# A change to a kernel

A Trainium2 kernel in raw Bass. Each change is traced through the code before it is run; then its result is given, and at the end why.

## The inputs

From the reference program:

~~~python
kernel_name = 'mk_gnn_ffn_d2_gnn_r16_7f3113'
~~~

The reference program's inputs, by name, type and shape:

~~~text
x: float32 [6250, 256]
src: int32 [106250]
dst: int32 [106250]
edge_attr_64: float32 [106250, 64]
L0_gnn_Wq: float32 [256, 256]
L0_gnn_bq: float32 [256]
L0_gnn_Wk: float32 [256, 256]
L0_gnn_bk: float32 [256]
L0_gnn_Wv: float32 [256, 256]
L0_gnn_bv: float32 [256]
L0_gnn_Wskip: float32 [256, 256]
L0_gnn_bskip: float32 [256]
L0_gnn_Wgate: float32 [1, 768]
L0_gnn_bgate: float32 [1]
L0_gnn_ln_w: float32 [256]
L0_gnn_ln_b: float32 [256]
L0_gnn_prelu_a: float32 []
L0_ffn_W_gat: float32 [256, 16]
L0_ffn_att_src: float32 [4, 4]
L0_ffn_att_dst: float32 [4, 4]
L0_ffn_b_gat: float32 [16]
L0_ffn_ln_gamma: float32 [16]
L0_ffn_ln_beta: float32 [16]
L0_ffn_W1: float32 [4, 256, 512]
L0_ffn_b1: float32 [4, 512]
L0_ffn_W2: float32 [4, 512, 256]
L0_ffn_b2: float32 [4, 256]
L0_ffn_edge_index: int32 [2, 65536]
L1_gnn_W: float32 [256, 256]
L1_gnn_W_e: float32 [64, 256]
L1_gnn_att_src: float32 [8, 32]
L1_gnn_att_dst: float32 [8, 32]
L1_gnn_att_edge: float32 [8, 32]
L1_gnn_bias: float32 [256]
L1_gnn_gamma: float32 [256]
L1_gnn_beta: float32 [256]
L1_ffn_Wr: float32 [256, 8]
L1_ffn_br: float32 [8]
L1_ffn_W1: float32 [8, 256, 256]
L1_ffn_b1: float32 [8, 256]
L1_ffn_g1: float32 [8, 256]
L1_ffn_be1: float32 [8, 256]
L1_ffn_m1: float32 [8, 256]
L1_ffn_v1: float32 [8, 256]
L1_ffn_W2: float32 [8, 256, 256]
L1_ffn_b2: float32 [8, 256]
L1_ffn_g2: float32 [8, 256]
L1_ffn_be2: float32 [8, 256]
L1_ffn_m2: float32 [8, 256]
L1_ffn_v2: float32 [8, 256]
L1_ffn_Wo: float32 [8, 256, 256]
L1_ffn_bo: float32 [8, 256]
~~~

## The kernel

This version passes the check below. Parts that the changes do not touch are left out, as marked.

~~~python
from contextlib import ExitStack
import numpy as np
import concourse.bass as bass
from concourse import mybir
F32 = mybir.dt.float32
BF16 = mybir.dt.bfloat16
I32 = mybir.dt.int32
ALU = mybir.AluOpType
ACT = mybir.ActivationFunctionType
AX = mybir.AxisListType.X
P = 128
N = 6250
D = 256
# ... lines 14 to 24 left out
U = 4
DEPTH = 4
# ... lines 27 to 33 left out
        self.tiles = 2 * self.pairs
# ... lines 35 to 37 left out
        self.blocks = -(-self.steps // P)
# ... lines 39 to 41 left out
GRAPH = EdgeList("g", 106250)
HOP = EdgeList("f", HOPS + NP)
R = 16
ROUNDS = GRAPH.steps // R
RS = R // 2
# ... lines 47 to 49 left out
class Tally:
    def __init__(self, eng, sem):
        self.eng, self.sem = eng, sem
        self.before, self.per, self.turn, self.here = 0, 0, 0, 0
# ... lines 54 to 60 left out
    def done(self, ins):
        self.here += 1
        ins.then_inc(self.sem, 1)
        self.eng.wait_ge(self.sem, self.before + self.per * self.turn + self.here)
class Scope:
# ... lines 66 to 69 left out
        for sem in self.sems:
            self.nc.gpsimd.sem_clear(sem)
            self.nc.release_semaphore(sem)
    def sb(self, name, shape, dt=F32):
        return self.ctx.enter_context(self.nc.sbuf_tensor(f"{self.name}_{name}", shape, dt))
    def ps(self, name, shape, dt=F32):
        return self.ctx.enter_context(self.nc.psum_tensor(f"{self.name}_{name}", shape, dt))
    def gather_sem(self, name):
        return self.nc.alloc_semaphore(f"{self.name}_{name}")
    def sem(self, name):
        self.sems.append(self.nc.alloc_semaphore(f"{self.name}_{name}"))
        return self.sems[-1]
# ... lines 82 to 93 left out
        block = ctx.enter_context(nc.Block())
# ... lines 95 to 108 left out
            dve.tensor_scalar(K["ident"][:, :], K["frow"][:, :], K["pcol"][:, 0:1], None, ALU.is_equal)
            dve.tensor_scalar(K["below"][:, :], K["frow"][:, :], K["pcol"][:, 0:1], None, ALU.is_gt)
            dve.tensor_scalar(K["minus_col"][:, :], K["pcol"][:, :], -1.0, None, ALU.mult)
# ... lines 112 to 127 left out
def stage_sort(nc, T, K, places):
    B = 8
# ... lines 130 to 132 left out
    with ExitStack() as ctx:
# ... lines 134 to 139 left out
        ident = s.sb("ident", [P, P], BF16)
# ... lines 141 to 158 left out
        pr = s.ps("pr", [P, 512])
        loaded = s.sem("loaded")
        made = s.sem("made")
        hot = s.sem("hot")
# ... lines 163 to 176 left out
        block = ctx.enter_context(nc.Block())
# ... lines 178 to 184 left out
        def _(dve):
# ... lines 186 to 191 left out
            dve.tensor_copy(ident[:, :], K["ident"][:, :]).then_inc(made, 1)
# ... lines 193 to 199 left out
            with dve.Fori(0, TURNS // 2) as i:
                for h in range(2):
                    g = 2 * i + h
                    dve.wait_ge(counted, g + 1)
                    build(h, g * B).then_inc(hot, 1)
            dve.wait_ge(all_counted, 1)
            dve.tensor_scalar(total[:, :], pr[:, 0:NT], 1.0, None, ALU.add).then_inc(total_ready, 1)
# ... lines 207 to 245 left out
        def _(pe):
# ... lines 247 to 258 left out
            with pe.Fori(0, TURNS // 2) as i:
                for h in range(2):
                    pe.wait_ge(hot, 2 * i + h + 1)
# ... lines 262 to 264 left out
            pe.matmul(pr[:, 0:NT], zeros[:, :], zeros[:, 0:NT], start=False, stop=True).then_inc(all_counted, 1)
# ... lines 266 to 322 left out
class Scatter:
    B = 8
    def __init__(self, s, places, first, last, loops=False, placed=None):
# ... lines 326 to 330 left out
        self.staged = s.sem("scatter_staged")
        self.put = [s.gather_sem("put0"), s.gather_sem("put1")]
    def pool(self, pool, T):
        of, B = self.places, self.B
# ... lines 335 to 338 left out
        with pool.Fori(0, self.turns) as i:
            for h in range(2):
# ... lines 341 to 345 left out
                pool.tensor_copy(self.pos[:, h, :], of.pos[:, bass.ds(at, B)]).then_inc(self.staged, 1)
                pool.wait_ge(self.staged, 2 * i + h + 1)
# ... lines 348 to 362 left out
        stored = s.sem("stored")
        block = ctx.enter_context(nc.Block())
# ... lines 365 to 376 left out
def stage_schedule(nc, T, K, L):
    B, W = L.blocks, L.blocks * P
    with ExitStack() as ctx:
# ... lines 380 to 398 left out
        i_row_i = s.sb("i_row_i", [1, W // 2], I32)
        j_row_i = s.sb("j_row_i", [1, W // 2], I32)
# ... lines 401 to 406 stand in the diff
        prow = s.ps("prow", [1, 2, 512])
        pt = s.ps("pt", [P, 4, 512])
# ... lines 409 to 414 left out
        got_rows = s.gather_sem("got_rows")
        rel_ready = s.sem("rel_ready")
# ... lines 417 to 422 stand in the diff
        pair_rows = T[L.name + "_dst"].rearrange("(j e) -> j e", e=2 * P)
        dst_rows = T[L.name + "_dst"].rearrange("(j e) -> j e", e=P)
# ... lines 425 to 437 left out
        def _(sp):
            sp.wait_ge(filled, 1)
            with nc.allow_non_contiguous_dma(reason="one destination of each pair of tiles"):
# ... lines 441 to 443 left out
            sp.wait_ge(rel_ready, 1)
            sp.dma_start(T[L.name + "_rel_rows"].rearrange("(b s) e -> s b e", s=P), rel[:, :, :]).then_inc(stored, 16)
# ... lines 446 to 455 stand in the diff
            dve.memset(ones[:, :], 1.0)
            dve.memset(last_i[:, :], 1 << 28).then_inc(filled, 1)
# ... lines 458 to 479 left out
            dve.tensor_scalar(j_row_i[:, :], j_row[:, :], float(L.pairs - 1), None, ALU.min)
            link.done(dve.tensor_tensor(i_of[:, :], stop[:, :], j_of[:, :], ALU.subtract))
            link.done(dve.tensor_scalar(j_of[:, :], j_of[:, :], float(L.pairs - 1), 2.0, ALU.min, ALU.mult))
# ... lines 483 to 485 left out
            dve.tensor_scalar(far[:, :], stop[:, :], float(L.real_stops) - 0.5, FAR, ALU.is_gt, ALU.mult)
            link.done(dve.tensor_scalar(i_of[:, :], i_of[:, :], float(P), None, ALU.mult))
            link.done(dve.tensor_tensor(i_of[:, :], i_of[:, :], far[:, :], ALU.add))
            dve.wait_ge(got_rows, 32 * B)
            link.done(dve.tensor_copy(val[:, :, :, :], got[:, :, :, :]))
# ... lines 491 to 496 stand in the diff
                    w = min(512, W - h * 512)
                    link.done(dve.tensor_copy(to[:, h * 512:h * 512 + w], pt[:, 2 * k + h, 0:w]))
# ... lines 499 to 519 left out
class Norm:
# ... lines 521 to 555 left out
    def scalar(self, act, K, c):
        act.wait_ge(self.var_ready, c + 1)
        act.activation(self.sd[:, :], self.mv[:, :, 1], ACT.Sqrt, bias=K["eps"][:, 0:1]).then_inc(self.sd_ready, 1)
# ... lines 559 to 572 left out
def stage_l0_project(nc, T, K, places):
    H, C = 4, 64
    V = C + 1
    WV = H * V
    with ExitStack() as ctx:
# ... lines 578 to 581 left out
        bias = s.sb("bias", [P, 4 * D])
# ... lines 583 to 589 left out
        stored = s.sem("stored")
        spilled = s.sem("spilled")
        scatter = Scatter(s, places, places.early, HOP_TILES - LATE)
        block = ctx.enter_context(nc.Block())
# ... lines 594 to 597 left out
        def _(sp):
# ... lines 599 to 602 left out
            for k, m in enumerate(names):
                sp.dma_start(w[:, k, :, :], T["L0_gnn_W" + m].rearrange("(a p) f -> p a f", p=P)).then_inc(loaded, 16)
                sp.dma_start(bias[:, k * D:(k + 1) * D], bcast_rows(T["L0_gnn_b" + m], P)).then_inc(loaded, 16)
# ... lines 606 to 622 left out
        def _(dve):
# ... lines 624 to 628 left out
            def add_bias(c, tiles):
                for t in tiles:
# ... lines 631 to 634 left out
                    dve.tensor_tensor(to, pq[:, t % 2, 3 * D:4 * D].rearrange("p (h c) -> p h c", h=H),
                                      bias[:, 3 * D:4 * D].rearrange("p (h c) -> p h c", h=H), ALU.add).then_inc(biased, 1)
# ... lines 637 to 679 left out
def stage_l0_edges(nc, T, K):
    L, H, C = GRAPH, 4, 64
    V = C + 1
    WV = H * V
    ROW = D + WV
    RH = R * H
    NT = NODE_TILES
    B4 = R // U
    NB = 12
    HB = 3
# ... lines 690 to 692 left out
    BATCHES = ROUNDS * B4
    AS = 4
    FIRST = 2 * RS + 3
    assert LOOP * B4 % NB == 0 and LOOP * B4 % HB == 0 and ROUNDS == 2 + LOOP * TIMES + 2
    with ExitStack() as ctx:
        s = Scope(nc, ctx, "b")
        src = s.sb("src", [P, L.steps], I32)
        rel = s.sb("rel", [P, L.steps])
        i_row = s.sb("i_row", [1, L.stops], I32)
        keys = s.sb("keys", [P, NT, D])
# ... lines 703 to 710 stand in the diff
        acc = s.sb("acc", [P, AS, WV])
        faded_acc = s.sb("faded_acc", [P, WV])
# ... lines 713 to 715 left out
        rel0 = s.sb("rel0", [H, ROUNDS])
# ... lines 717 to 737 left out
        drop = s.sb("drop", [H, 1])
        fade = s.sb("fade", [H, 1])
# ... lines 740 to 753 stand in the diff
        set_up = s.sem("set_up")
        early_in = s.sem("early_in")
        late_in = s.sem("late_in")
# ... lines 757 to 763 stand in the diff
        multiplied = s.sem("multiplied")
        one_ready = s.sem("one_ready")
# ... lines 766 to 783 left out
        summed = s.sem("summed")
        added = s.sem("added")
# ... lines 786 to 792 stand in the diff
        def mask_rows(p, a, b):
            return T[L.name + "_masks"][bass.ds(p * R, R), a:b].unsqueeze(1).broadcast_to((R, H, b - a))
        def load_masks(dma, p):
            dma.dma_start(early[0:RH, :], mask_rows(p, 0, EARLY)).then_inc(early_in, 16)
            dma.dma_start(late[0:RH, :], mask_rows(p, EARLY, MASK)).then_inc(late_in, 16)
            dma.dma_start(of[:, 1:1 + 2 * R], T[L.name + "_links"][bass.ds(p, 1), :].rearrange("a n -> (a n)").partition_broadcast(H)
                          ).then_inc(links_in, 16)
        @block.sync
        def _(sp):
            def store(p, q):
                half = p * (RS // 2) + q
# ... lines 804 to 811 stand in the diff
            with nc.allow_non_contiguous_dma(reason="one value of each round"):
                sp.dma_start(rel0[:, :], T[L.name + "_rel_rows"][0:L.steps, 0:1].rearrange("(p r) a -> p (r a)", r=R)[:, 0]
# ... lines 814 to 822 stand in the diff
        def _(pool):
            pool.iota(lane_i[:, :], pattern=[[0, 2]], base=0, channel_multiplier=1).then_inc(iotas, 1)
# ... lines 825 to 850 left out
        @block.scalar
        def _(act):
# ... lines 853 to 862 stand in the diff
                for u in range(U):
                    ins = act.activation(apart[:, b % 2, u, :], K["frow"][:, :], ACT.Abs, bias=rel[:, bass.ds(p * R + b * U + u, 1)])
                ins.then_inc(apart_ready, 1)
            def make_hot(p, b):
                m = p * B4 + b
                act.wait_ge(apart_ready, m + 1)
                if not isinstance(p, int) or p:
                    act.wait_ge(summed, 2 * (m - B4) + 2)
                act.activation(hot[:, b, :, :], apart[:, b % 2, :, :], ACT.Relu, scale=-1.0, bias=K["ones"][:, 0:1]).then_inc(hot_ready, 1)
            def round_(p, at, two_ahead, ahead, now_, behind):
                if ahead:
                    make_hot_t(p + 1, at + 1, 3)
                if behind:
                    make_hot(p - 1, 1)
                    make_apart(p - 1, 2)
                if two_ahead:
                    make_hot_t(p + 2, at + 2, 0)
                if behind:
                    make_hot(p - 1, 2)
                    make_apart(p - 1, 3)
                if two_ahead:
                    make_hot_t(p + 2, at + 2, 1)
                if now_:
                    act.wait_ge(drop_ready, p + 1)
                    act.activation(fade[:, :], drop[:, :], ACT.Exp, scale=SCALE).then_inc(fade_ready, 1)
                if behind:
                    make_hot(p - 1, 3)
                if now_:
                    make_apart(p, 0)
                    act.wait_ge(diff_ready, p + 1)
                    act.activation(exps[:, :], now[:, :], ACT.Exp, scale=SCALE).then_inc(exp_ready, 1)
                    make_hot(p, 0)
                    act.wait_ge(weights_out, p + 1)
                    act.activation(weight[:, :], px[:, 2 * P + 2 * R:2 * P + 2 * R + H + RH], ACT.Copy).then_inc(weights_ready, 1)
                if ahead:
                    load_masks(act, p + 1)
                if two_ahead:
                    make_hot_t(p + 2, at + 2, 2)
                if now_:
                    make_apart(p, 1)
# ... lines 903 to 912 left out
            round_(ROUNDS - 2, ROUNDS - 2, False, True, True, True)
            round_(ROUNDS - 1, ROUNDS - 1, False, False, True, True)
            round_(ROUNDS, ROUNDS, False, False, False, True)
        @block.vector
        def _(dve):
# ... lines 918 to 920 left out
            dve.memset(late[:, :], 0.0)
            link.done(dve.memset(of[:, :], -BIG))
# ... lines 923 to 931 stand in the diff
            link.done(dve.tensor_scalar(cols_i[:, :], cols_i[:, :], H - 1, None, ALU.bitwise_and))
            dve.tensor_copy(cols[:, :], cols_i[:, :])
# ... lines 934 to 938 left out
            link.done(dve.tensor_scalar(rel[:, :], rel[:, :], -1.0, None, ALU.mult))
# ... lines 940 to 976 left out
                dve.scalar_tensor_tensor(fade_mat[:, :], K["ident"][0:H, 0:H], fade[:, 0:1], K["ident"][0:H, 0:H], ALU.mult, ALU.subtract
                                         ).then_inc(fade_mat_ready, 1)
# ... lines 979 to 984 left out
            def fade_last(p):
                if not isinstance(p, int) or p:
                    dve.wait_ge(added, p * RS)
                dve.scalar_tensor_tensor(faded_acc[:, :].rearrange("p (h v) -> p h v", v=V),
                                         weight[:, 0:H].unsqueeze(2).broadcast_to((P, H, V)), 1.0,
                                         acc[:, AS - 1, :].rearrange("p (h v) -> p h v", v=V), ALU.add, ALU.mult).then_inc(faded, 1)
            def weigh(p, b, k):
# ... lines 992 to 998 stand in the diff
                else:
                    dve.wait_ge(added, g)
                if n % 2 == 0 and (not isinstance(p, int) or p or n >= AS):
# ... lines 1002 to 1008 stand in the diff
                    if behind:
                        weigh(p - 1, b, slot(at - 1, b))
                def score_of(b):
                    if ahead:
                        score(p + 1, at + 1, b, slot(at + 1, b), turn + (B4 * (at + 1) + b) // NB)
# ... lines 1014 to 1023 stand in the diff
                if behind:
                    fade_last(p - 1)
                score_of(0)
                if now_:
                    spans(p)
                weigh_of(1)
                adds(0, 1)
                weigh_of(2)
                if now_:
                    chains(p)
                score_of(1)
                adds(2, 3)
                weigh_of(3)
                if now_:
                    differences(p)
                score_of(2)
                adds(4, 5)
                score_of(3)
# ... lines 1042 to 1052 left out
            round_(ROUNDS - 2, ROUNDS - 2, 0, True, True, True, True)
            round_(ROUNDS - 1, ROUNDS - 1, 0, False, True, True, True)
            round_(ROUNDS, ROUNDS, 0, False, False, True, True)
            round_(ROUNDS + 1, ROUNDS + 1, 0, False, False, False, True)
        @block.tensor
        def _(pe):
# ... lines 1059 to 1074 stand in the diff
                if not isinstance(m, int) or m >= 2:
                    pe.wait_ge(multiplied, m - 1)
                for u in range(U):
# ... lines 1078 to 1094 stand in the diff
                if not isinstance(p, int) or p:
                    pe.wait_ge(weights_ready, p)
                pe.transpose(p_one, one[:, at % LOOP, :], K["ident"][:, :]).then_inc(one_turned, 1)
# ... lines 1098 to 1103 left out
            def turn_weights(p):
                pe.wait_ge(fade_mat_ready, p + 1)
                if not isinstance(p, int) or p:
                    pe.wait_ge(rhs_ready, B4 * p)
                pe.matmul(p_fade, first_hot[:, :], fade_mat[:, :], start=True, stop=True).then_inc(fade_out, 1)
# ... lines 1109 to 1154 stand in the diff
            with pe.Fori(0, TIMES) as i:
                for c in range(LOOP):
                    round_(LOOP * i + 2 + c, 2 + c, True, True, True, True)
            round_(ROUNDS - 2, ROUNDS - 2, False, True, True, True)
            round_(ROUNDS - 1, ROUNDS - 1, False, False, True, True)
            round_(ROUNDS, ROUNDS, False, False, False, True)
def stage_softmax(nc, T, K, L, H, scale, score):
    B, S = L.blocks, L.steps
    W = B * P
    with ExitStack() as ctx:
# ... lines 1165 to 1167 left out
        rel = s.sb("rel", [P, B, P])
# ... lines 1169 to 1200 left out
        block = ctx.enter_context(nc.Block())
# ... lines 1202 to 1345 left out
def over_tiles(ap, tiles=TPC):
# ... lines 1347 to 1352 left out
class EdgeScores:
    L, H, A = GRAPH, 8, 64
    TILES = 8
    RING = 4
    PER = 16
    HALVES = GRAPH.tiles // TILES
# ... lines 1359 to 1383 left out
    def store(self, sp, T, a, b):
        sp.wait_ge(self.edge_ready, 2 + b)
        a, b = a * self.TILES, b * self.TILES
        sp.dma_start(T[self.L.name + "_edge"][:, a:b, :], self.edge[:, a:b, :]).then_inc(self.kept, 16)
# ... lines 1388 to 1395 left out
    def load(self, act, T, n, slot):
        rows, to = T["edge_attr_64"], self.attr[:, slot, :, :]
        if not isinstance(n, int) or n < self.FULL:
            act.dma_start(to, rows[bass.ds(n * (self.TILES * P), self.TILES * P), :].rearrange("(u p) a -> p u a", p=P)
                          ).then_inc(self.attr_in[slot], 16)
            return
        at = self.FULL * self.TILES * P
# ... lines 1403 to 1405 left out
        act.dma_start(to[:, 0:whole, :], rows[at:at + whole * P, :].rearrange("(u p) a -> p u a", p=P)).then_inc(self.attr_in[slot], 16)
# ... lines 1407 to 1412 left out
    def keep(self, act, n, m):
# ... lines 1414 to 1431 left out
def stage_l0_finish(nc, T, K):
    H, W = 4, D
    V = W // H + 1
    E = EdgeScores
    with ExitStack() as ctx:
# ... lines 1437 to 1462 left out
        stored = s.sem("stored")
# ... lines 1464 to 1466 left out
        block = ctx.enter_context(nc.Block())
        def slot(buffers, c):
            return buffers[:, bass.ds(c % 2 * TPC, TPC), :]
        @block.sync
        def _(sp):
            def load(c, h):
                sp.dma_start(slot(skips, c), chunk_of(T["l0_skip"], c)).then_inc(loaded[h], 16)
                sp.dma_start(slot(x0s, c), chunk_of(T["x0"], c)).then_inc(loaded[h], 16)
# ... lines 1475 to 1495 left out
            with sp.Fori(0, CHUNKS // 2) as i:
                for h in range(2):
# ... lines 1498 to 1501 left out
                    sp.dma_start(chunk_of(T["x1"], c), slot(outs, c)).then_inc(stored, 16)
            edges.store(sp, T, 0, 6 * E.PER)
            sp.wait_ge(out_ready, CHUNKS + 1)
            sp.dma_start(chunk_of(T["x1"], CHUNKS - 1), slot(outs, CHUNKS - 1)).then_inc(stored, 16)
# ... lines 1506 to 1513 left out
        def _(dve):
# ... lines 1515 to 1519 left out
            def finish(c, h, turn):
                skip, x0, out = slot(skips, c), slot(x0s, c), slot(outs, c)
                acc = slot(accs, c).rearrange("p t (h v) -> p t h v", v=V)
# ... lines 1523 to 1554 left out
        def _(act):
            def gates(c):
                act.wait_ge(z_ready, c + 1)
                act.activation(gate[:, :], z[:, :], ACT.Sigmoid, bias=g_bias[:, 0:1]).then_inc(gate_ready, 1)
# ... lines 1559 to 1588 left out
def stage_hop_project(nc, T, K):
    H, E = 4, 4
    W = H * E
# ... lines 1592 to 1604 left out
        stored = s.sem("stored")
        block = ctx.enter_context(nc.Block())
# ... lines 1607 to 1665 left out
def stage_masks(nc, T, K, L):
    B, W = L.blocks, L.blocks * P
    with ExitStack() as ctx:
        s = Scope(nc, ctx, "k" + L.name)
        key = s.sb("key", [P, B, P])
        rel = s.sb("rel", [P, B, P])
# ... lines 1672 to 1679 left out
        keep = s.sb("keep", [1, L.stops])
# ... lines 1681 to 1687 left out
        stored = s.sem("stored")
        block = ctx.enter_context(nc.Block())
        key_rows = T[L.name + "_key_rows"]
        @block.sync
        def _(sp):
            for to, of in ((key, "_key_rows"), (rel, "_rel_rows")):
                sp.dma_start(to[:, :, :], T[L.name + of].rearrange("(b s) e -> s b e", s=P)).then_inc(loaded, 16)
            sp.dma_start(stop_i[:, :], T[L.name + "_i_row"][0:L.stops].partition_broadcast(NODE_TILES)).then_inc(stops_in, 16)
            sp.wait_ge(filled, 1)
            with nc.allow_non_contiguous_dma(reason="the first and last destination of each step"):
                for k, at in enumerate((0, P - 1)):
                    sp.dma_start(ends[:, 1 + k:1 + 2 * R:2],
                                 key_rows[0:ROUNDS * R, at:at + 1].rearrange("(p r) a -> p (r a)", r=R)).then_inc(ends_in, 16)
# ... lines 1701 to 1706 left out
            sp.dma_start(T[L.name + "_keep"].rearrange("(a s) -> a s", a=1), keep[:, :]).then_inc(stored, 16)
# ... lines 1708 to 1742 left out
def stage_l1_edges(nc, T, K, acc):
    L, H, C = GRAPH, 8, 32
    V = C + 1
    WV = H * V
    ROW = WV + H
    NT = NODE_TILES
    B4 = R // U
    SUMS = 4
    assert 3 * RS % SUMS == 0
    with ExitStack() as ctx:
        s = Scope(nc, ctx, "w")
        src = s.sb("src", [P, L.steps], I32)
        rel = s.sb("rel", [P, L.steps])
# ... lines 1756 to 1758 left out
        got = s.sb("got", [P, 3, R, ROW])
        edge = s.sb("edge", [P, L.tiles, H])
        spread = s.sb("spread", [P, B4, U * P])
# ... lines 1762 to 1764 left out
        hot = s.sb("hot", [P, 3, U, P])
        hot_t = s.sb("hot_t", [P, B4, U * P], BF16)
# ... lines 1767 to 1800 left out
        pa = s.ps("pa", [P, SUMS, 512])
# ... lines 1802 to 1807 left out
        spread_in = [s.sem(f"spread_in{b}") for b in range(B4)]
# ... lines 1809 to 1836 left out
        added = s.sem("added")
        block = ctx.enter_context(nc.Block())
        rel_flat = T[L.name + "_rel_rows"].rearrange("s e -> (s e)")
# ... lines 1840 to 1844 left out
        def tiles(found):
            return [nc.s_assert_within(x, 0, NT - 1, skip_runtime_bounds_check_because=WHY) for x in found]
# ... lines 1847 to 1899 left out
        def _(act):
            def make_hot(p, k, b):
# ... lines 1902 to 1904 left out
                act.activation(hot[:, (k * B4 + b) % 3, :, :], apart[:, k, b * U:(b + 1) * U, :], ACT.Relu, scale=-1.0,
                               bias=K["ones"][:, 0:1]).then_inc(hot_ready, 1)
# ... lines 1907 to 1910 left out
            def make_hot_t(p, b):
# ... lines 1912 to 1917 left out
                act.activation(hot_t[:, b, :], spread[:, b, :], ACT.Relu, scale=-1.0,
                               bias=K["ones"][:, 0:1]).then_inc(hot_t_ready, 1)
            def round_(p, k, ahead, now_, behind):
                def hot_of(q, b):
                    if (behind if q == -1 else now_):
                        make_hot(p + q, (k + q) % 3, b)
                def hot_t_of(b):
                    if ahead:
                        make_hot_t(p + 1, b)
                def apart_of(b):
                    if ahead:
                        make_apart(p + 1, (k + 1) % 3, b)
                hot_t_of(0)
                hot_of(-1, 1)
                hot_t_of(1)
                apart_of(0)
                hot_of(-1, 2)
                hot_t_of(2)
                if now_:
                    act.wait_ge(drop_ready, p + 1)
                    act.activation(fade[:, :], drop[:, :], ACT.Exp).then_inc(fade_ready, 1)
                apart_of(1)
                hot_t_of(3)
                hot_of(-1, 3)
                apart_of(2)
                if now_:
                    act.wait_ge(diff_ready, p + 1)
                    act.activation(exps[:, :], now[:, :], ACT.Exp).then_inc(exp_ready, 1)
                    if ahead:
                        load_masks(act, p + 1)
                hot_of(0, 0)
                apart_of(3)
# ... lines 1950 to 2022 left out
                dve.scalar_tensor_tensor(fade_mat[:, :], K["ident"][0:H, 0:H], fade[:, 0:1], K["ident"][0:H, 0:H], ALU.mult, ALU.subtract
                                         ).then_inc(fade_mat_ready, 1)
# ... lines 2025 to 2037 left out
            def add(p, k, n, tile):
                g = p * RS + n
                dve.wait_ge(summed, g + 1)
                dve.wait_ge(added, p * (RS + 1) + n + 1)
                to = acc[:, bass.ds(tile, 1), :].rearrange("p a w -> p (a w)")
                dve.tensor_tensor(to, to, pa[:, (k * RS + n) % SUMS, 0:WV], ALU.add).then_inc(added, 1)
# ... lines 2044 to 2049 left out
            def round_(p, k, turn, now_, behind, late_adds):
                one_back, two_back = (k - 1) % 3, (k - 2) % 3
                n = 2 * RS if now_ else RS if behind else 2
                skip = 0 if late_adds else 2
                found = [None] * skip + list(values(ij_row[0:1, bass.ds(p, 1), skip:n].rearrange("a p s -> a (p s)"), DVE))
                tile = [None] * skip + tiles(found[skip:min(n, RS)])
                if now_:
                    score(p, k, turn, found[RS:n])
                if behind:
                    dve.wait_ge(weights_out, p)
                    weigh(p - 1, one_back, 0)
                if late_adds:
                    add(p - 2, two_back, RS - 2, tile[0])
                    add(p - 2, two_back, RS - 1, tile[1])
                if behind:
                    fade_first(p - 1, tile[2])
                if now_:
                    spans(p)
                if behind:
                    weigh(p - 1, one_back, 1)
                    add(p - 1, one_back, 0, tile[2])
                    add(p - 1, one_back, 1, tile[3])
                if now_:
                    chains(p)
                if behind:
                    weigh(p - 1, one_back, 2)
                    add(p - 1, one_back, 2, tile[4])
                    add(p - 1, one_back, 3, tile[5])
                    weigh(p - 1, one_back, 3)
                if now_:
                    differences(p)
                if behind:
                    add(p - 1, one_back, 4, tile[6])
                    add(p - 1, one_back, 5, tile[7])
# ... lines 2084 to 2101 left out
        def _(pe):
# ... lines 2103 to 2112 left out
            def sums(p, k, b):
                pe.wait_ge(rhs_ready, p * B4 + b + 1)
                pe.wait_ge(hot_ready, p * B4 + b + 1)
                for n in range(2 * b, 2 * b + 2):
                    if not isinstance(p, int) or p * RS + n >= SUMS:
                        pe.wait_ge(added, p * (RS + 1) + n - SUMS + 2 + (n - SUMS) // RS)
                    for u in range(2 * n, 2 * n + 2):
                        mm = pe.matmul(pa[:, (k * RS + n) % SUMS, 0:WV], hot[:, (k * B4 + b) % 3, u - b * U, :], got[:, k, u, 0:WV],
                                       start=(u == 2 * n), stop=(u == 2 * n + 1))
                    mm.then_inc(summed, 1)
# ... lines 2123 to 2139 left out
            def round_(p, k, ahead, now_, behind):
                if ahead:
                    tile = tiles(values(i_row[0:1, bass.ds((p + 1) * RS, RS)], PE))
                def sums_of(b):
                    if behind:
                        sums(p - 1, (k - 1) % 3, b)
                def hop_of(n):
                    if now_:
                        hop(p, n)
                def expand_of(b):
                    if ahead:
                        expand(p + 1, b, tile)
                hop_of(0)
                sums_of(0)
                expand_of(0)
                hop_of(1)
                sums_of(1)
                expand_of(1)
                hop_of(2)
                sums_of(2)
                expand_of(2)
                expand_of(3)
                sums_of(3)
                hop_of(3)
# ... lines 2164 to 2172 left out
def stage_hop_sum(nc, T, K, weight, rows, acc):
    L, H, W = HOP, 4, 16
# ... lines 2175 to 2178 left out
    with ExitStack() as ctx:
        s = Scope(nc, ctx, "af")
        rel = s.sb("rel", [P, L.steps])
# ... lines 2182 to 2185 left out
        hot = s.sb("hot", [P, DEPTH, U, P], BF16)
        acc3 = s.sb("acc3", [P, NODE_TILES, 3 * Q])
        pa = s.ps("pa", [P, DEPTH, 512])
# ... lines 2189 to 2194 left out
        added = s.sem("added")
        block = ctx.enter_context(nc.Block())
# ... lines 2197 to 2263 left out
def stage_hop_gate(nc, T, K, acc):
    H, E, NT = 4, 4, NODE_TILES
    W = H * E
# ... lines 2267 to 2279 left out
        at = s.sb("at", [P, NT, E])
# ... lines 2281 to 2291 left out
        stored = s.sem("stored")
        block = ctx.enter_context(nc.Block())
# ... lines 2294 to 2353 left out
def stage_hop_scores_and_experts(nc, T, K, score, kept):
    L, H, W, KEEP = HOP, 4, 20, 16
    E, F = 4, 2 * D
    FC = F // P
# ... lines 2358 to 2368 left out
    with ExitStack() as ctx:
# ... lines 2370 to 2372 left out
        got = s.sb("got", [P, DEPTH, U, W])
        spread = s.sb("spread", [P, DEPTH, U * P])
        hot = s.sb("hot", [P, DEPTH, U * P], BF16)
# ... lines 2376 to 2379 left out
        sums = s.sb("sums", [P, DEPTH, U * H])
# ... lines 2381 to 2393 left out
        spread_in = [s.sem(f"spread_in{h}") for h in range(DEPTH)]
# ... lines 2395 to 2412 left out
        block = ctx.enter_context(nc.Block())
        rel_flat = T[L.name + "_rel_rows"].rearrange("s e -> (s e)")
# ... lines 2415 to 2456 left out
        def _(act):
# ... lines 2458 to 2472 left out
            with act.Fori(0, CHUNKS) as c:
                for k in range(SLOTS):
                    g, h = c * SLOTS + k, k % DEPTH
                    act.wait_ge(spread_in[h], 16 * (c * (SLOTS // DEPTH) + k // DEPTH + 1))
                    act.activation(spread[:, h, :], spread[:, h, :], ACT.Abs, bias=K["minus_col"][:, 0:1]).then_inc(apart_ready, 1)
                    act.wait_ge(apart_ready, DEPTH + g + 1)
                    act.wait_ge(dst_out, g + 1)
                    act.activation(hot[:, h, :], spread[:, h, :], ACT.Relu, scale=-1.0, bias=K["ones"][:, 0:1]).then_inc(hot_ready, 1)
                    if k == SLOTS // 2:
                        n.scalar(act, K, c + 1)
                    for kind, e, f in pieces[k]:
                        if kind == "up":
                            act.wait_ge(up, (c * E + e) * FC + f + 1)
                            act.activation(hid[:, e % 2, f, :].rearrange("p (h r) -> p h r", h=2), ph[:, f % 2, :, 0:HALF], ACT.Gelu,
                                           bias=b1[:, e * FC + f:e * FC + f + 1]).then_inc(hid_ready, 1)
# ... lines 2488 to 2490 left out
        def _(dve):
# ... lines 2492 to 2501 left out
            with dve.Fori(0, CHUNKS) as c:
                link.loop(c, 2)
                for k in range(SLOTS):
# ... lines 2505 to 2527 left out
                    dve.scalar_tensor_tensor(score[:, bass.ds(g * U, U), :].rearrange("p u h -> p (u h)"), sums[:, h, :], 0.2,
                                             sums[:, h, :], ALU.mult, ALU.max).then_inc(scored, 1)
            link.leave(CHUNKS)
        @block.tensor
        def _(pe):
# ... lines 2533 to 2540 left out
            pe.transpose(ph[:, 0, 0, 0:E * FC], b1r[:, :], K["ident"][0:E * FC, 0:E * FC]).then_inc(b1_turned, 1)
# ... lines 2542 to 2577 left out
def stage_l1_project(nc, T, K):
    H, E = 8, 4
    V = D // H + 1
    WV = H * V
    with ExitStack() as ctx:
# ... lines 2583 to 2607 left out
        stored = s.sem("stored")
        ones_set = s.sem("ones_set")
        block = ctx.enter_context(nc.Block())
# ... lines 2611 to 2650 left out
        def _(dve):
# ... lines 2652 to 2667 left out
            def back(c):
# ... lines 2669 to 2673 left out
                dve.tensor_reduce(row[:, :, WV:WV + H], by_head(t1[:, :, :]), AX, ALU.add).then_inc(src_ready, 1)
# ... lines 2675 to 2721 left out
def stage_l1_finish(nc, T, K, sums):
    H, W = 8, D
    V = W // H + 1
    with ExitStack() as ctx:
# ... lines 2726 to 2729 left out
        bias = s.sb("bias", [P, D])
# ... lines 2731 to 2739 left out
        stored = s.sem("stored")
        block = ctx.enter_context(nc.Block())
        def slot(buffers, c):
            return buffers[:, bass.ds(c % 2 * TPC, TPC), :]
        @block.sync
        def _(sp):
# ... lines 2746 to 2749 left out
            sp.dma_start(slot(xns, 0), chunk_of(T["l1_xn"], 0)).then_inc(loaded[0], 16)
            sp.dma_start(slot(x2s, 0), chunk_of(T["x2"], 0)).then_inc(loaded[0], 16)
            with sp.Fori(0, CHUNKS // 2) as i:
                for h in range(2):
                    c = 2 * i + h
                    sp.wait_ge(out_ready, c + 1)
                    sp.dma_start(slot(xns, c + 1), chunk_of(T["l1_xn"], c + 1)).then_inc(loaded[1 - h], 16)
                    sp.dma_start(slot(x2s, c + 1), chunk_of(T["x2"], c + 1)).then_inc(loaded[1 - h], 16)
                    sp.wait_ge(out_ready, c + 2)
                    sp.dma_start(chunk_of(T["x3"], c), slot(outs, c)).then_inc(stored, 16)
            sp.wait_ge(out_ready, CHUNKS + 1)
            sp.dma_start(chunk_of(T["x3"], CHUNKS - 1), slot(outs, CHUNKS - 1)).then_inc(stored, 16)
            sp.wait_ge(stored, 16 * (CHUNKS + 1))
        @block.vector
        def _(dve):
            link = Tally(dve, s.sem("dve"))
            dve.wait_ge(params, 48)
            def finish(c, h, turn):
                xn, x2, out = slot(xns, c), slot(x2s, c), slot(outs, c)
                acc = sums[:, bass.ds(c * TPC, TPC), :].rearrange("p t (h v) -> p t h v", v=V)
# ... lines 2770 to 2792 left out
def stage_experts3(nc, T, K):
    E = 8
    BN_EPS = 0.001
    with ExitStack() as ctx:
# ... lines 2797 to 2834 left out
        stored = s.sem("stored")
        block = ctx.enter_context(nc.Block())
# ... lines 2837 to 2844 left out
        def slot(t):
            return po[:, t // 2, t % 2 * D:(t % 2 + 1) * D]
        @block.sync
        def _(sp):
# ... lines 2849 to 2869 left out
            acc = acc_of(CHUNKS - 1)
            sp.dma_start(T["out"][at:at + full * P, :].rearrange("(t p) f -> p t f", p=P), acc[:, 0:full, :]).then_inc(stored, 16)
            at += full * P
            sp.dma_start(T["out"][at:N, :], acc[0:N - at, full, :]).then_inc(stored, 16)
            sp.wait_ge(stored, 16 * (CHUNKS + 2))
        @block.vector
        def _(dve):
# ... lines 2877 to 2906 left out
            def start(c):
                acc = acc_of(c)
# ... lines 2909 to 2917 left out
            def add(c, e):
                acc = acc_of(c)
                for b in range(PAIRS):
                    g = (c * E + e) * PAIRS + b
                    dve.wait_ge(down, g + 1)
                    dve.wait_ge(acc_done, g + 1)
                    for t in range(2 * b, min(2 * b + 2, TPC)):
                        ins = dve.scalar_tensor_tensor(acc[:, t, :], slot(t), prob[:, t, e:e + 1], acc[:, t, :], ALU.mult, ALU.add)
                    ins.then_inc(acc_done, 1)
# ... lines 2927 to 2943 left out
        def _(act):
            act.wait_ge(var_ready, 1)
            act.activation(sdv[:, :, :], par[:, :, 4, :], ACT.Sqrt, bias=bn_eps[:, 0:1]).then_inc(bn_sd, 1)
# ... lines 2947 to 2958 left out
            def chunk(c, more):
                for k, (layer, e) in enumerate(order):
                    to = (h1, h2)[layer]
                    for f in range(2):
                        act.wait_ge(up, c * PER + 2 * k + f + 1)
                        act.activation(to[:, e % 2, f, :].rearrange("p (h r) -> p h r", h=2), ph[:, f, :, 0:HALF], ACT.Relu,
                                       scale=bn[:, layer, 0, 2 * e + f:2 * e + f + 1],
                                       bias=bn[:, layer, 1, 2 * e + f:2 * e + f + 1]).then_inc(act_done, 1)
# ... lines 2967 to 2978 left out
        def _(pe):
# ... lines 2980 to 3031 left out
            for k in range(2):
                mm = pe.transpose(po[:, k, 0:5 * 2 * E], raw[:, k, :], K["ident"][0:5 * 2 * E, 0:5 * 2 * E])
# ... lines 3034 to 3040 left out
def scratch_shapes():
    shapes = {"x0": ([NP, D], F32)}
    for L in (GRAPH, HOP):
# ... lines 3044 to 3050 stand in the diff
    shapes.update({"g_masks": ([GRAPH.blocks * P, MASK], F32), "g_links": ([ROUNDS, 2 * R], F32),
                   "g_edge": ([P, GRAPH.tiles, 8], F32)})
# ... lines 3053 to 3067 left out
        T[name] = nc.dram_tensor("tmp_" + name, shape, dt).ap()
    with ExitStack() as ctx:
        K = {name: ctx.enter_context(nc.sbuf_tensor("const_" + name, shape, F32)) for name, shape in
             (("frow", [P, P]), ("pcol", [P, 1]), ("minus_col", [P, 1]), ("ident", [P, P]), ("below", [P, P]), ("ones", [P, P]), ("eps", [P, 1]))}
# ... lines 3072 to 3111 left out
~~~

## The check

Each version is built for the chip and then run in the instruction-level simulator with its race detector on. The run must end, and the outputs must be finite and agree with the reference within bounds. A version can fail by a data race, a semaphore race, a deadlock, NaN or inf, wrong values, a read of memory that it has not written, or a refusal by the build. The simulator fills memory that was never written with NaN and refuses most reads of bytes that still belong to an earlier tile.

## Change 1, to the kernel above

~~~diff
--- before.py
+++ after.py
@@ -401,6 +401,7 @@
         got = s.sb("got", [P, 2, B, P], I32)
         val = s.sb("val", [P, 2, B, P])
         rel = s.sb("rel", [P, B, P])
+        rel16 = s.sb("rel16", [P, B, P], BF16)
         src_t = s.sb("src_t", [P, W], I32)
         rel_t = s.sb("rel_t", [P, W])
         pj = s.ps("pj", [P, 512])
@@ -417,6 +418,7 @@
         turned = s.sem("turned")
         stored = s.sem("stored")
         t_ready = s.sem("t_ready")
+        rel16_ready = s.sem("rel16_ready")
         block = ctx.enter_context(nc.Block())
         full = L.pairs // P * P
         rest = L.pairs - full
@@ -446,10 +448,12 @@
             sp.dma_start(T[L.name + "_key_rows"].rearrange("(b s) e -> s b e", s=P), val[:, 1, :, :]).then_inc(stored, 16)
             sp.dma_start(T[L.name + "_i_row"].rearrange("(a s) -> a s", a=1), i_row_i[:, :]).then_inc(stored, 16)
             sp.dma_start(T[L.name + "_j_row"].rearrange("(a s) -> a s", a=1), j_row_i[:, :]).then_inc(stored, 16)
+            sp.wait_ge(rel16_ready, 1)
+            sp.dma_start(T[L.name + "_rel_rows16"].rearrange("(b s) e -> s b e", s=P), rel16[:, :, :]).then_inc(stored, 16)
             sp.wait_ge(t_ready, 1)
             sp.dma_start(T[L.name + "_src_t"], src_t[:, 0:L.steps]).then_inc(stored, 16)
             sp.dma_start(T[L.name + "_rel_t"], rel_t[:, 0:L.steps]).then_inc(stored, 16)
-            sp.wait_ge(stored, 96)
+            sp.wait_ge(stored, 112)
         @block.vector
         def _(dve):
             link = Tally(dve, s.sem("dve"))
@@ -491,6 +495,7 @@
             link.done(dve.tensor_tensor(rel[:, :, :], val[:, 1, :, :], i_of[:, :].unsqueeze(2).broadcast_to((P, B, P)),
                                         ALU.subtract))
             dve.sem_inc(rel_ready, 1)
+            dve.tensor_copy(rel16[:, :, :], rel[:, :, :]).then_inc(rel16_ready, 1)
             dve.wait_ge(turned, 1)
             for k, to in enumerate((src_t, rel_t)):
                 for h in range(2):
@@ -703,8 +708,7 @@
         keep = s.sb("keep", [P, L.stops])
         idx = s.sb("idx", [P, NB, U], I32)
         got = s.sb("got", [P, NB, U, ROW])
-        rows16 = s.sb("rows16", [P, L.blocks, P], BF16)
-        ident16 = s.sb("ident16", [P, P], BF16)
+        spread = s.sb("spread", [P, 2, B4 // 2, U * P], BF16)
         hot_t = s.sb("hot_t", [P, HB, U * P])
         apart = s.sb("apart", [P, 2, U, P], BF16)
         hot = s.sb("hot", [P, B4, U, P])
@@ -740,14 +744,11 @@
         fade_mat = s.sb("fade_mat", [H, H])
         first_hot = s.sb("first_hot", [H, P])
         pk = s.ps("pk", [P, 2, U * D])
-        pr = s.ps("pr", [P, U * P])
         px = s.ps("px", [P, 512])
-        pa = s.ps("pa", [P, 2, 512])
+        pa = s.ps("pa", [P, 3, 512])
         p_one, p_chain, p_tops = px[:, 0:P], px[0:H, P:P + 2 * R], px[:, 2 * P:2 * P + 2 * R]
         p_fade, p_weight = px[:, 2 * P + 2 * R:2 * P + 2 * R + H], px[:, 2 * P + 2 * R + H:3 * P + 2 * R + H]
         src_in = s.sem("src_in")
-        rows_in = s.sem("rows_in")
-        rows_ready = s.sem("rows_ready")
         keys_in = [s.sem("keys_in0"), s.sem("keys_in1")]
         loaded = s.sem("loaded")
         iotas = s.sem("iotas")
@@ -757,7 +758,7 @@
         links_in = s.sem("links_in")
         got_in = [s.gather_sem(f"got_in{k}") for k in range(NB)]
         idx_ready = s.sem("idx_ready")
-        rows_spread = s.sem("rows_spread")
+        spread_in = [s.sem("spread_in0"), s.sem("spread_in1")]
         rows_apart = s.sem("rows_apart")
         hot_t_ready = s.sem("hot_t_ready")
         expanded = s.sem("expanded")
@@ -786,7 +787,8 @@
         faded = s.sem("faded")
         stored = [s.sem("stored0"), s.sem("stored1")]
         block = ctx.enter_context(nc.Block())
-        staged = hot[:, 0:2, :, :].rearrange("p a u e -> p (a u) e")
+        rel_flat = T[L.name + "_rel_rows16"].rearrange("s e -> (s e)")
+        HALVES = 2 * ROUNDS
         WHY = "the numbers of tiles are clamped where they are made"
         def slot(p, b):
             return (B4 * p + b) % NB
@@ -804,8 +806,15 @@
                 sp.wait_ge(added, RS * p + 2 * q + 2)
                 sp.dma_start(T[L.name + "_acc"][bass.ds(half, 1), :, :, :].rearrange("a p n w -> (a p) n w"),
                              acc[:, q % 2 * 2:q % 2 * 2 + 2, :]).then_inc(stored[q % 2], 16)
+            def spread_rows(p, h):
+                half = 2 * p + h
+                if not isinstance(half, int) or half >= 2:
+                    sp.wait_ge(rows_apart, 2 * (half - 2) + 2)
+                sp.dma_start(spread[:, h, :, :], rel_flat[bass.ds(half * (R // 2 * P), R // 2 * P)].rearrange("(b e) -> b e", b=B4 // 2)
+                             .partition_broadcast(P)).then_inc(spread_in[h], 16)
             sp.dma_start(src[:, :], T[L.name + "_src_t"]).then_inc(src_in, 16)
-            sp.dma_start(staged, T[L.name + "_rel_rows"].rearrange("(b s) e -> s b e", s=P)).then_inc(rows_in, 16)
+            for h in range(2):
+                spread_rows(0, h)
             sp.dma_start(i_row[:, :], T[L.name + "_i_row"][0:L.stops].rearrange("(a s) -> a s", a=1)).then_inc(loaded, 16)
             sp.dma_start(keys[:, 0:FIRST, :], rows_of(T["l0_k"])[:, 0:FIRST, :]).then_inc(keys_in[0], 16)
             sp.dma_start(rel[:, :], T[L.name + "_rel_t"]).then_inc(loaded, 16)
@@ -814,9 +823,26 @@
                              .partition_broadcast(H)).then_inc(loaded, 16)
             sp.dma_start(keep[:, :], T[L.name + "_keep"].partition_broadcast(P)).then_inc(loaded, 16)
             sp.dma_start(keys[:, FIRST:NT, :], rows_of(T["l0_k"])[:, FIRST:NT, :]).then_inc(keys_in[1], 16)
-            with sp.Fori(0, ROUNDS) as p:
-                for q in range(RS // 2):
-                    store(p, q)
+            def round_(p, two_ahead, behind, two_behind):
+                if two_ahead:
+                    spread_rows(p + 2, 0)
+                if two_behind:
+                    store(p - 2, RS // 2 - 1)
+                if two_ahead:
+                    spread_rows(p + 2, 1)
+                if behind:
+                    for q in range(RS // 2 - 1):
+                        store(p - 1, q)
+            for h in range(2):
+                spread_rows(1, h)
+            round_(0, True, False, False)
+            round_(1, True, True, False)
+            with sp.Fori(2, ROUNDS - 2) as p:
+                round_(p, True, True, True)
+            for p in range(ROUNDS - 2, ROUNDS):
+                round_(p, False, True, True)
+            round_(ROUNDS, False, True, True)
+            round_(ROUNDS + 1, False, False, True)
             for h in range(2):
                 sp.wait_ge(stored[h], 16 * ROUNDS * RS // 4)
         @block.gpsimd
@@ -853,10 +879,10 @@
             def make_hot_t(p, at, b):
                 m = p * B4 + b
                 k = (at * B4 + b) % HB
-                act.wait_ge(rows_spread, m + 1)
+                act.wait_ge(spread_in[b // 2], 16 * (p + 1))
                 if not isinstance(m, int) or m >= HB:
                     act.wait_ge(expanded, m - HB + 1)
-                act.activation(hot_t[:, k, :], pr[:, :], ACT.Abs, bias=K["minus_col"][:, 0:1]).then_inc(rows_apart, 1)
+                act.activation(hot_t[:, k, :], spread[:, b // 2, b % 2, :], ACT.Abs, bias=K["minus_col"][:, 0:1]).then_inc(rows_apart, 1)
                 act.wait_ge(rows_apart, m + 1)
                 act.activation(hot_t[:, k, :], hot_t[:, k, :], ACT.Relu, scale=-1.0, bias=K["ones"][:, 0:1]).then_inc(hot_t_ready, 1)
             def make_apart(p, b):
@@ -923,9 +949,6 @@
             dve.sem_inc(set_up, 1)
             dve.memset(acc[:, AS - 1, :], 0.0)
             link.done(dve.memset(chain[:, 0:1], -BIG))
-            dve.tensor_copy(ident16[:, :], K["ident"][:, :])
-            dve.wait_ge(rows_in, 16)
-            dve.tensor_scalar(rows16[:, :, :], staged, -1.0, float(P), ALU.max, ALU.min).then_inc(rows_ready, 1)
             dve.wait_ge(iotas, 2)
             dve.tensor_scalar(lane_i[:, 0:1], lane_i[:, 0:1], H.bit_length() - 1, None, ALU.arith_shift_right)
             dve.tensor_scalar(lane_i[:, 1:2], lane_i[:, 1:2], H - 1, None, ALU.bitwise_and)
@@ -992,7 +1015,7 @@
                 rows = got[:, k, :, D:ROW].rearrange("p u (h v) -> p u h v", h=H)
                 w = weight[:, H + b * U * H:H + (b + 1) * U * H].rearrange("p (u h) -> p u h", h=H)
                 dve.tensor_tensor(rows, rows, w.unsqueeze(3).broadcast_to((P, U, H, V)), ALU.mult).then_inc(rhs_ready, 1)
-            def add(p, n):
+            def add(p, at, n):
                 g = p * RS + n
                 if n == 0:
                     dve.wait_ge(faded, p + 1)
@@ -1002,7 +1025,7 @@
                     dve.wait_ge(stored[n // 2 % 2], 16 * (RS // AS * p + n // AS))
                 dve.wait_ge(summed, g + 1)
                 before = faded_acc[:, :] if n == 0 else acc[:, (n - 1) % AS, :]
-                dve.scalar_tensor_tensor(acc[:, n % AS, :], before, keep[:, bass.ds(g, 1)], pa[:, n % 2, 0:WV], ALU.mult, ALU.add
+                dve.scalar_tensor_tensor(acc[:, n % AS, :], before, keep[:, bass.ds(g, 1)], pa[:, (at * RS + n) % 3, 0:WV], ALU.mult, ALU.add
                                          ).then_inc(added, 1)
             def round_(p, at, turn, ahead, now_, behind, two_behind):
                 def weigh_of(b):
@@ -1014,10 +1037,10 @@
                 def adds(*stops):
                     if behind:
                         for n in stops:
-                            add(p - 1, n)
+                            add(p - 1, at - 1, n)
                 if two_behind:
-                    add(p - 2, RS - 2)
-                    add(p - 2, RS - 1)
+                    add(p - 2, at - 2, RS - 2)
+                    add(p - 2, at - 2, RS - 1)
                 if behind:
                     dve.wait_ge(weights_ready, p)
                 weigh_of(0)
@@ -1059,16 +1082,6 @@
             def tiles(p, a, b):
                 return nc.values_load_multi_w_load_instructions(i_row[0:1, bass.ds(p * RS + a, b - a)], engines=[mybir.EngineType.PE],
                                                                 min_val=0, max_val=NT - 1, skip_runtime_bounds_check_because=WHY)[1]
-            def spread_rows(p, b):
-                m = p * B4 + b
-                if not isinstance(m, int) or m:
-                    pe.wait_ge(rows_apart, m)
-                block, col = (p // (P // R), p % (P // R) * R)
-                for u in range(U):
-                    of_step = ident16[:, bass.ds(col + b * U + u, 1)].broadcast_to((P, P))
-                    mm = pe.matmul(pr[:, u * P:(u + 1) * P], of_step, rows16[:, bass.ds(block, 1), :].rearrange("p a e -> p (a e)"),
-                                   start=True, stop=True)
-                mm.then_inc(rows_spread, 1)
             def expand(p, at, b, tile):
                 m = p * B4 + b
                 pe.wait_ge(hot_t_ready, m + 1)
@@ -1078,17 +1091,17 @@
                     mm = pe.matmul(pk[:, b % 2, u * D:(u + 1) * D], hot_t[:, (at * B4 + b) % HB, u * P:(u + 1) * P],
                                    keys[:, bass.ds(tile[u // 2], 1), :], start=True, stop=True)
                 mm.then_inc(expanded, 1)
-            def sums(p, b, k):
+            def sums(p, at, b, k, *stops):
                 m = p * B4 + b
                 pe.wait_ge(hot_ready, m + 1)
                 pe.wait_ge(rhs_ready, m + 1)
-                for n in range(2 * b, 2 * b + 2):
+                for n in stops:
                     g = p * RS + n
-                    if not isinstance(g, int) or g >= 2:
-                        pe.wait_ge(added, g - 1)
+                    if not isinstance(g, int) or g >= 3:
+                        pe.wait_ge(added, g - 2)
                     for u in range(2):
                         v = 2 * (n - 2 * b) + u
-                        mm = pe.matmul(pa[:, n % 2, 0:WV], hot[:, b, v, :], got[:, k, v, D:ROW], start=(u == 0), stop=(u == 1))
+                        mm = pe.matmul(pa[:, (at * RS + n) % 3, 0:WV], hot[:, b, v, :], got[:, k, v, D:ROW], start=(u == 0), stop=(u == 1))
                     mm.then_inc(summed, 1)
             def turn_scores(p, at):
                 pe.wait_ge(one_ready, B4 * (p + 1))
@@ -1109,46 +1122,36 @@
                 pe.wait_ge(exp_ready, p + 1)
                 pe.transpose(p_weight, exps[:, :], K["ident"][:, :]).then_inc(weights_out, 1)
             def round_(p, at, two_ahead, ahead, now_, behind):
-                if ahead:
-                    tile = tiles(p + 1, 2, 10 if two_ahead else 8)
-                def sums_of(b):
+                def sums_of(b, *stops):
                     if behind:
-                        sums(p - 1, b, slot(at - 1, b))
+                        sums(p - 1, at - 1, b, slot(at - 1, b), *stops)
                 def expand_of(n):
                     if ahead if n < B4 else two_ahead:
                         expand(p + 1 + n // B4, at + 1 + n // B4, n % B4, tile[2 * n - 2:2 * n])
-                def spread_of(b):
-                    if two_ahead:
-                        spread_rows(p + 2, b)
                 if now_:
                     turn_scores(p, at)
+                if ahead:
+                    tile = tiles(p + 1, 2, 10 if two_ahead else 8)
                 expand_of(1)
-                sums_of(0)
-                spread_of(0)
+                sums_of(0, 0, 1)
                 if now_:
                     chain_ends(p)
                 expand_of(2)
-                sums_of(1)
-                spread_of(1)
+                sums_of(1, 2, 3)
                 if now_:
                     spread_tops(p)
                 expand_of(3)
-                sums_of(2)
-                spread_of(2)
+                sums_of(2, 4, 5)
+                sums_of(3, 6)
                 if now_:
                     turn_weights(p)
                 expand_of(4)
-                sums_of(3)
-                spread_of(3)
-            pe.wait_ge(rows_ready, 1)
-            for b in range(HB):
-                spread_rows(0, b)
+                sums_of(3, 7)
             pe.wait_ge(loaded, 64)
             pe.wait_ge(keys_in[0], 16)
             tile = tiles(0, 0, 10)
             for m in range(B4 + 1):
                 expand(m // B4, m // B4, m % B4, tile[2 * m:2 * m + 2])
-                spread_rows((m + 3) // B4, (m + 3) % B4)
             round_(0, 0, True, True, True, False)
             pe.wait_ge(keys_in[1], 16)
             round_(1, 1, True, True, True, True)
@@ -3044,7 +3047,7 @@
         n = L.name
         shapes.update({
             n + "_src": ([L.tiles * P], I32), n + "_dst": ([L.tiles * P], I32),
-            n + "_rel_rows": ([L.blocks * P, P], F32), n + "_key_rows": ([L.blocks * P, P], F32),
+            n + "_rel_rows": ([L.blocks * P, P], F32), n + "_rel_rows16": ([L.blocks * P, P], BF16), n + "_key_rows": ([L.blocks * P, P], F32),
             n + "_i_row": ([L.blocks * P // 2], I32), n + "_j_row": ([L.blocks * P // 2], I32),
             n + "_src_t": ([P, L.steps], I32), n + "_rel_t": ([P, L.steps], F32),
         })
~~~

### Trace

1. Hunks in order.
 - Schedule: new SBUF `rel16` (BF16), semaphore `rel16_ready`, a DVE copy, one more SP store, final wait 96 to 112.
 - L0 edges: `rows16`, `ident16`, `pr`, `rows_in`, `rows_ready` and `rows_spread` go. `spread` [P,2,2,512] BF16 and two `spread_in` semaphores come, and `pa` has 3 banks.
 - SP: new `spread_rows` DMAs, and stores arranged in rounds.
 - ACT: `make_hot_t` reads `spread`.
 - DVE: row preparation goes; `add` takes `at` and indexes `pa` modulo 3.
 - PE: `spread_rows` goes; `sums` takes explicit stops and waits `added` at g-2; the tile load moves behind `turn_scores`.
 - Scratch: `_rel_rows16` for both lists.

2. Schedule. `link.done` makes DVE wait for the `rel` subtraction, then `tensor_copy(rel16, rel)` increments `rel16_ready` on completion. SP waits for 1 before its DMA, and DVE reaches the copy before `wait_ge(turned, 1)`, so SP does not wait on anything that depends on it. Stores: rel_rows, key_rows, i_row, j_row, rel16, src_t, rel_t are 7, and 7*16 = 112. Both DMA ends are BF16, so there is no cast, which the Trainium skill's page on DMA reserves for GpSimd.

3. Does BF16 damage values, now that the clamp to [-1, 128] is gone? Eight significant bits hold every integer up to 256 exactly, so lanes 0..127 are exact. A value beyond 256 rounds to at least 256 in magnitude and cannot land on a lane. Padding (`FAR`) is finite unless `FAR`, whose value is left out, is near the BF16 maximum. `Abs` then `Relu(1 - x)` gives 0 for all of these. The old one-hot matmul summed over other rows; nothing sums now. Values hold.

4. PSUM: `pk` is 2*1024 fp32 = 4 banks, `px` 1, `pa` 3, total 8; before it was 4+1+1+2 = 8. SBUF in the edge stage grows by 4096 B less `ident16` (256 B) and `rows16`, which is 256 B per block. The printed large tiles (`keys`, 49 tiles if N is padded to tiles, 50176; `got` 99072; `hot` 8192; `hot_t` 6144 and so on) stay well below 208 KiB, though the full total is left out.

5. `spread_rows` shapes. `half * 1024`, length 1024, reshaped to [2, 512] and broadcast to [P,2,512]; the destination `spread[:, h, :, :]` is [P,2,512]. Half h of round p holds batches 2h and 2h+1; ACT reads `spread[:, b // 2, b % 2, :]`, [P,512], into `hot_t[:, k, :]`, [P,512]. The last half is 2*ROUNDS-1, ending at ROUNDS*R*P = steps*P, within blocks*P*P.

6. Can a spread DMA overwrite rows still being read, or two DMAs mix on one semaphore? Half 2 waits `rows_apart` 2, which are the Abs reads of m=0,1; half 3 waits 4; half 2p+4 waits 4p+6, reads through m=4p+5 = (p+1, 1). ACT emits m in order: (p+1,3), (p+2,0), (p+2,1), (p+2,2). Each of those reads had waited `spread_in[b // 2] >= 16*(p+1)`, so the previous DMA of that semaphore had landed fully. One in flight per semaphore; closed by `sp.wait_ge(rows_apart, 2 * (half - 2) + 2)`.

7. SP counts. Spreads 0 and 1 come first, then rounds 0, 1, 2..ROUNDS-3 bring 2..ROUNDS-1. `store(p-1, 0..2)` runs in rounds 1..ROUNDS, `store(p-2, 3)` in rounds 2..ROUNDS+1. Each round is stored four times, two per `stored` semaphore, matching 16*ROUNDS*RS//4.

8. Start-up deadlock? `spread_rows(1, 1)` needs `rows_apart` 4, whose m=3 needs `expanded` 1. PE's first expand needs `loaded` 64 and `keys_in[0]`, all issued earlier by SP. Round 0's half 4 needs m=5, hence `expanded` 3, hence `multiplied` 1. Half 5 needs m=7, the first ACT call of round 0, needing `expanded` 5, which the five initial expands give. ACT's initial calls are left out; the first printed call being (1,3) fits m=0..6.

9. Steady deadlock? In DVE round p, `add(p-1, 4)` waits for `store(p-1, 0)`, which SP issues after `spread_rows(p+2, 1)`. That needs `rows_apart` 4p+8, m=4p+7, ACT's first action in round p, needing `expanded` 4p+5: `expand_of(4)` of PE round p-1. That expand needs `multiplied` 4p+3, from DVE round p-1. No link returns to DVE round p. `add(p-1, 2)` needs `store(p-2, 3)`, which SP places before that second spread and which needs only DVE's opening `add(p-2, 7)`. `add(p-2, 6)` needs `store(p-2, 1)`, in SP round p-1. The chain runs backward each time.

10. `stored` waits: is a count filled by a later store? `store(p, 2)` needs `added` 8p+6, hence add 4, which waited 16*(2p+1) on `stored[0]`; the other slots go likewise. One store per semaphore in flight.

11. `pa` ring. Stop g uses bank (at*8+n)%3, and PE waits `added` g-2, so add g-3, the last reader of that bank, is complete. Does `at` agree with p modulo 3 in the loop? `LOOP * B4 % NB == 0` with 4 and 12 forces LOOP to a multiple of 3, so at=2+c and p=LOOP*i+2+c agree. DVE uses at-1 and at-2 with the same formula; its loop call is left out, but the existing `slot(at - 1, b)` requires the same congruence. PE write and DVE read are thus in different banks, or ordered by `summed` and `added`, as the Trainium skill's PSUM page asks.

12. PE reordering. Moving stop 6 before `turn_weights(p)` needs `added` through add 3, `weigh(p-1, 3)`, and `make_hot(p-1, 3)`. DVE does adds(2,3) and weigh 3 before `differences(p)`; ACT does that hot before `diff_ready`. No cycle. Stop 7 waits for add 4, after `expand_of(4)`, and DVE's next-round add 7 follows. Stop 1 waits for add 6 of the previous round, which opens DVE's round. In `sums`, v = 2*(n-2b)+u remains 0..3.

13. Orders lost with `rows_ready` and `rows_spread`: does ACT read DVE-prepared data earlier? `make_hot_t` reads only `spread` and constants. `make_apart` reads the scaled `rel`, but its first call follows `drop_ready` 1, after DVE's set-up. `hot` no longer doubles as `staged`. The order of writes into `px` is unchanged. No visible name removed is still used.

14. Weighing. No fault is met. The riskiest new access is the spread DMA into a half ACT may be reading, closed by the `rows_apart` wait of step 6; second is the three-bank ring, closed by `pe.wait_ge(added, g - 2)`. Remaining doubt lies in the left-out calls and the builder's handling of the two-dimensional broadcast. The version is expected to pass.

Verdict before the run: it passes the check (chance of passing: 83 in 100).

### Result

The version passed the check. It also gave the right result on a Trainium2 chip.

## Why change 1 passed

A near version deadlocked:

~~~text
DeadlockException: Deadlock detected!
simulate(): machine quiescent with 6 timeline(s) still parked — deadlock:
  Core 0: PE waits for ACT, ACT waits for SP, SP waits for DVE, DVE waits for PE.
  The program has branches, so an instruction said to be still to come may never run.
  Core 0: PE is stuck at I-4837 (EventSemaphore, just before kernel.py:1083): b_hot_t_ready (Sem186) is 10 and must be >= 11. ACT I-2783 (Activation, kernel.py:879) would add 1, but comes 2 instructions after I-2780, where ACT is stuck; 17 more instructions would add to it.
[cut]
~~~

From that version to this one:

~~~diff
--- before.py
+++ after.py
@@ -824,16 +824,24 @@
             sp.dma_start(keep[:, :], T[L.name + "_keep"].partition_broadcast(P)).then_inc(loaded, 16)
             sp.dma_start(keys[:, FIRST:NT, :], rows_of(T["l0_k"])[:, FIRST:NT, :]).then_inc(keys_in[1], 16)
-            def round_(p, ahead):
-                for h in range(2):
-                    if ahead:
-                        spread_rows(p + 2, h)
-                    for q in range(RS // 4):
-                        store(p, h * (RS // 4) + q)
+            def round_(p, two_ahead, behind, two_behind):
+                if two_ahead:
+                    spread_rows(p + 2, 0)
+                if two_behind:
+                    store(p - 2, RS // 2 - 1)
+                if two_ahead:
+                    spread_rows(p + 2, 1)
+                if behind:
+                    for q in range(RS // 2 - 1):
+                        store(p - 1, q)
             for h in range(2):
                 spread_rows(1, h)
-            with sp.Fori(0, ROUNDS - 2) as p:
-                round_(p, True)
+            round_(0, True, False, False)
+            round_(1, True, True, False)
+            with sp.Fori(2, ROUNDS - 2) as p:
+                round_(p, True, True, True)
             for p in range(ROUNDS - 2, ROUNDS):
-                round_(p, False)
+                round_(p, False, True, True)
+            round_(ROUNDS, False, True, True)
+            round_(ROUNDS + 1, False, False, True)
             for h in range(2):
                 sp.wait_ge(stored[h], 16 * ROUNDS * RS // 4)
~~~

The risk is SP's one in-order program: a spread queued behind a store waits for the whole sum path. The rule comes from the code and the message.

In the near version SP ran `spread_rows(p + 2, h)`, then two stores of round p, for each half. So `spread_rows(2, 1)` stood behind `store(0, 1)`, which waits for `added` 4, that is, adds 0 to 3. Add 2 needs stop 2 summed. In PE's round 1, `expand_of(2)`, m = 10, precedes the sums of stops 2 and 3, and it waits for `hot_t_ready` 11. ACT makes that one from half 5, the late spread. This fits the message: PE at `hot_t_ready` 10 of 11, ACT on SP, SP on DVE, DVE on PE. The exact SP store is cut from the message, so `store(0, 1)` is likely rather than named.

Here `round_` issues both spreads of p + 2 before any store of p - 1. Only `store(p - 2, RS // 2 - 1)` stands between them, and its last add opens DVE's round p, fed by stop 7 from the end of PE's round p - 1. The second spread waits for m = 4p + 7, ACT's first action of round p, so nothing before it needs `expand_of(2)` of PE's round p + 1, its consumer.

The trace in hindsight. The forecast was right. Step 9 decided it: it placed `store(p-2, 3)` before the second spread and `store(p-1, 0)` after it, and followed `rows_apart` 4p + 8 back to `expand_of(4)` of PE round p - 1. It did not spell out the danger the near run shows, a spread held by a store whose sums follow the expand needing that spread. Steps 4, 8 and 11 leaned partly on left-out lines: the space total, ACT's opening calls, DVE's loop call. The pass settles those doubts, and that about the broadcast DMA, for this version; the right result on the chip is reported separately.

To carry over. When a prefetch DMA shares an in-order issuing engine with stores, trace each store's wait through the other engines' issue order and check that it does not need the prefetch queued behind it.
